# A change to a kernel

A Trainium2 kernel in raw Bass. Each change is traced through the code before it is run; then its result is given, and at the end why.

## The inputs

The reference program's inputs, by name, type and shape:

~~~text
x: float32 [64, 64, 128]
ctx_1024: float32 [64, 64, 128]
mask_Bx16xSxS2_ff0: float32 [64, 16, 64, 64]
L0_xattn_W_q: float32 [128, 256]
L0_xattn_W_k: float32 [128, 256]
L0_xattn_W_v: float32 [128, 128]
L0_xattn_W_o: float32 [128, 128]
L0_xattn_lambda_q1: float32 [16, 8]
L0_xattn_lambda_k1: float32 [16, 8]
L0_xattn_lambda_q2: float32 [16, 8]
L0_xattn_lambda_k2: float32 [16, 8]
L0_xattn_rms_scale: float32 [8]
L0_ffn_expert_sel: float32 [32, 128]
L0_ffn_keys: float32 [32, 128, 64]
L0_ffn_values: float32 [32, 64, 128]
~~~

## The kernel

This version passes the check below. Parts that the changes do not touch are left out, as marked.

~~~python
from contextlib import ExitStack
import concourse.bass as bass
from concourse import mybir
ALU = mybir.AluOpType
ACT = mybir.ActivationFunctionType
AX = mybir.AxisListType
F32 = mybir.dt.float32
F16 = mybir.dt.float16
BF16 = mybir.dt.bfloat16
I32 = mybir.dt.int32
P = 128
B, S, D = 64, 64, 128
H, DH = 16, 8
E, F, TOPK = 32, 64, 4
LAMBDA_INIT = 0.8
EPS = 1e-5
QK_SCALE = DH ** -0.5
NT = B * S // P
NG = 4
NU = NT * NG
HP = H // 2
NC = 8
TC = NT // NC
CW = TC * P
FT = E * F // P
EPT = P // F
KW, VW = E * F, FT * D
PIECE = 640
OW = 2 * HP * 2 * 9
RSQRT_MAGIC = float(0x5F3759DF)
HIDE = -3.0e38
NOMATCH = 3.0e38
DOWN_LAG = 4
SHIFT_LAG = 2
EXP_LAG = 3
TURN_LAG = 4
SPLIT_LAG = 5
PLAIN = 3
PLAIN_LAG = 6
PV_LAG = 7
OUT_LAG = 8
TB = 4
NB = NT // TB
def some(v):
    return not isinstance(v, int) or v > 0
def unit(i, e, g, lag):
    back, g2 = divmod(g - lag, NG)
    return i + back, (e + back) % TB, g2
def tile(i, e, ahead):
    return i + ahead, (e + ahead) % TB
def has(c, ahead):
    return not isinstance(c, int) or 0 <= c + ahead < NC
def real(i):
    return not isinstance(i, int) or 0 <= i < NT
def xattn_ffn(nc, x, ctx_in, mask, W_q, W_k, W_v, W_o, lq1, lk1, lq2, lk2, rms_scale,
              expert_sel, keys, values, out):
    with ExitStack() as stack:
        def sb(name, shape, dt=F32):
            return stack.enter_context(nc.sbuf_tensor(name, shape, dt))
        def sem(name):
            return stack.enter_context(nc.semaphore(name))
        ident = sb("ident", [P, P])
        ident_h = sb("ident_h", [P, P], F16)
        ident_bf = sb("ident_bf", [P, P], BF16)
        head_cols = sb("head_cols", [P, NG])
# ... lines 66 to 103 left out
        k_lo = [sb(f"k_lo{e}", [P, 2, P], F16) for e in range(2)]
        qm_hi = [sb(f"qm_hi{e}", [P, 4, NG, S], F16) for e in range(2)]
        qm_lo = [sb(f"qm_lo{e}", [P, 4, NG, S], F16) for e in range(2)]
        v_hi = [sb(f"v_hi{e}", [P, HP, 2, 2, 9], F16) for e in range(TB)]
# ... lines 108 to 143 left out
        bank = [stack.enter_context(nc.psum_tensor(f"bank{r}", [P, 512], F32)) for r in range(8)]
        sc_ps, pt_ps, o_ps, m_ps, m2_ps = bank[0:2], bank[2:4], bank[4:6], bank[6], bank[7]
        w_ps, y_ps, h_ps, g_ps, t_ps = bank[0], (bank[1], bank[6]), bank[2:4], bank[4:6], bank[7]
        x_in = [sem("x_in0"), sem("x_in1")]
# ... lines 148 to 214 left out
        y_turned = sem("y_turned")
        y_sum = sem("y_sum")
        stored = sem("stored")
        dve_seq = sem("dve_seq")
        h_done = sem("h_done")
        g_done = sem("g_done")
        relu_done = sem("relu_done")
        gated = sem("gated")
        gh_high = sem("gh_high")
        gh_low = sem("gh_low")
        used = sem("used")
        x_v = x.rearrange("b s d -> (b s) d").rearrange("(i p) d -> p i d", p=P)
        out_v = out.rearrange("b s d -> (b s) d").rearrange("(i p) d -> p i d", p=P)
        ctx_v = ctx_in.rearrange("b s d -> (b s) d").rearrange("(i p) d -> p i d", p=P)
        mask_v = mask.rearrange("b (n j) q k -> (j q) b n k", j=2)
        X0 = 4
        N_W = 16 * 3
        N_LAM = 16 * 4
        N_EW = 16 * 2
        N_WP = 16 * (2 * 2 * HP)
        block = stack.enter_context(nc.Block())
        @block.sync
        def _(sp):
            def load_mask(i, e):
                for b in range(2):
                    sp.dma_start(mask_sb[e][:, :, :, b, :].rearrange("p g r k -> p (g r) k"),
                                 mask_v[:, 2 * i + b]).then_inc(mask_in[e], 16)
            def load_ctx(i, e):
                sp.dma_start(ctx_sb[e][:, :], ctx_v[:, i, :]).then_inc(ctx_in_s[e], 16)
            def next_loads(i, e):
                if real(i + 2):
                    if some(i - 1):
                        sp.wait_ge(tr_done, i - 1)
                    load_ctx(i + 2, (e + 2) % TB)
                if some(i - 1):
                    sp.wait_ge(masked, NG * (i - 1))
                load_mask(i, e % 2)
            sp.dma_start(x_all[:, 0:X0, :], x_v[:, 0:X0, :]).then_inc(x_in[0], 16)
            load_ctx(0, 0)
            sp.dma_start(wq_raw[:, :], W_q).then_inc(w_in, 16)
            sp.dma_start(wk_raw[:, :], W_k).then_inc(w_in, 16)
            sp.dma_start(wv[:, :], W_v).then_inc(w_in, 16)
            load_ctx(1, 1)
            sp.dma_start(sel_rows[:, :], expert_sel).then_inc(sel_in, 16)
            next_loads(0, 0)
            sp.dma_start(x_all[:, X0:NT, :], x_v[:, X0:NT, :]).then_inc(x_in[1], 16)
            next_loads(1, 1)
            for a in range(4):
                src = (lq1, lk1, lq2, lk2)[a].rearrange("(o h) d -> o (h d)", o=1)
                sp.dma_start(lam_in[:, a, :], src.to_broadcast([P, H * DH])).then_inc(lam_in_s, 16)
            sp.dma_start(ew[:, 0:KW].rearrange("d (e f) -> d e f", e=E),
                         keys.rearrange("e d f -> d e f")).then_inc(ew_in, 16)
            sp.dma_start(ew[:, KW:].rearrange("p (t d) -> p t d", t=FT),
                         values.rearrange("(t e) f d -> (e f) t d", e=EPT)).then_inc(ew_in, 16)
            for i in range(2, 7):
                next_loads(i, i % TB)
            next_loads(7, 3)
            with sp.Fori(2, NB - 1) as t:
                for e in range(TB):
                    next_loads(TB * t + e, e)
            for b in range(2):
                for hp in range(HP):
                    r0 = (HP * b + hp) * DH
                    src = W_o.rearrange("(hp j d) n -> hp d j n", j=2, d=DH)[hp]
                    sp.dma_start(wo_raw[r0:r0 + DH, :, :], src).then_inc(wp_in, 16)
                    sp.dma_start(rms_col[r0:r0 + DH, :],
                                 rms_scale.rearrange("(d o) -> d o", o=1)).then_inc(wp_in, 16)
                next_loads(NT - TB + b, b)
            for e in range(2, TB):
                next_loads(NT - TB + e, e)
        @block.gpsimd
        def _(pool):
            nc.gpsimd.memset(ident[:, :], 0.0).then_inc(ident0, 1)
            pool.wait_ge(ident0, 1)
            nc.gpsimd.affine_select(out=ident[:, :], in_=ident[:, :], compare_op=ALU.not_equal, fill=1.0,
                                    base=0, pattern=[[-1, P]], channel_multiplier=1).then_inc(ident_ok, 1)
            for e in range(TB):
                nc.gpsimd.memset(v_lo[e][:, :, :, :, :], 0.0).then_inc(v_init, 1)
                nc.gpsimd.memset(v_hi[e][:, :, :, :, :], 0.0).then_inc(v_init, 1)
            pool.wait_ge(v_init, 2 * TB)
            for e in range(TB):
                for b in range(2):
                    r = slice(64 * b, 64 * b + 64)
                    nc.gpsimd.memset(v_hi[e][r, :, :, b, 8:9].rearrange("p n j v -> p (n j) v"), 1.0).then_inc(v_init, 1)
            def weights_low(t, cols):
                pool.wait_ge(ew_hi_ok, t)
                nc.gpsimd.tensor_tensor(ew_lo[:, cols], ew[:, cols], ew_hi[:, cols], ALU.subtract).then_inc(ew_lo_ok, 1)
            pool.wait_ge(heads_ok, 1)
            def one_head(i, e, h):
                if not real(i):
                    return
                pool.wait_ge(qk_lo, 2 * i + 1)
                if some(i - 1):
                    pool.wait_ge(scored, NG * (i - 1))
                kept = head_cols[:, :].unsqueeze(1).unsqueeze(3).to_broadcast([P, 2, NG, S])
                src = q_lo[e % 2][:, h * P:(h + 1) * P].rearrange("p (n s) -> p n s", n=2).unsqueeze(2)
                nc.gpsimd.tensor_tensor(qm_lo[e % 2][:, 2 * h:2 * h + 2, :, :], src.to_broadcast([P, 2, NG, S]), kept,
                                        ALU.mult).then_inc(qm_lo_ok, 1)
            def shift(i, e, g):
                if not real(i):
                    return
                pool.wait_ge(maxed, NG * i + g + 1)
                pr = prob[4 * (e % 2) + g][:, :, :, :].rearrange("p a b k -> p (a b) k")
                nc.gpsimd.tensor_tensor(pr, pr, rowmax[g][:, :].unsqueeze(2).to_broadcast([P, 8, S]),
                                        ALU.subtract).then_inc(shifted, 1)
            def plain_low(i, e):
                if not real(i):
                    return
                pool.wait_ge(plain, i + 1)
                nc.gpsimd.tensor_tensor(p_lo[PLAIN][:, :, :].rearrange("p a k -> p (a k)"), p_t[e % 2][:, :],
                                        p_hi[PLAIN][:, :, :].rearrange("p a k -> p (a k)"),
                                        ALU.subtract).then_inc(low_p, 1)
            def heads(c, part):
                os_c = os_all[:, bass.ts(c, TC), :].rearrange("p i (n v) -> p (i n) v", v=9)
                if part < 2:
                    pool.wait_ge(inv_done, c + 1)
                    if some(c):
                        pool.wait_ge(on_done, c)
                    half = slice(P // 2 * part, P // 2 * part + P // 2)
                    inv = linv[:, :, :].rearrange("p n h -> p (n h)")[:, half].unsqueeze(2).to_broadcast([P, P // 2, 8])
                    nc.gpsimd.tensor_tensor(om[:, :, :, :].rearrange("p n h v -> p (n h) v")[:, half, :],
                                            os_c[:, half, 0:8], inv, ALU.mult).then_inc(pool_own, 1)
                if part == 2:
                    pool.wait_ge(pool_own, 3 * c + 2)
                    nc.gpsimd.tensor_tensor(oc[:, :, :], om[:, :, 0, :], om[:, :, 1, :], ALU.subtract).then_inc(pool_own, 1)
                if part == 3:
                    pool.wait_ge(pool_own, 3 * c + 3)
                    nc.gpsimd.tensor_tensor(osq[:, :, :], oc[:, :, :], oc[:, :, :], ALU.mult).then_inc(sq_done, 1)
            def scale_heads(c):
                pool.wait_ge(rr_done, c + 1)
                if some(c):
                    pool.wait_ge(otr_done, c)
                nc.gpsimd.tensor_tensor(on[:, :, :], oc[:, :, :],
                                        sq_y[:, 0:64].unsqueeze(2).to_broadcast([P, 64, 8]),
                                        ALU.mult).then_inc(on_done, 1)
            def low_hidden(c, f):
                n = FT * c + f
                pool.wait_ge(gh_high, n + 1)
                if some(n - 7):
                    pool.wait_ge(used, n - 7)
                nc.gpsimd.tensor_tensor(gh_lo[f % 8][:, :], ghid[f % 4][:, :], gh_hi[f % 8][:, :],
                                        ALU.subtract).then_inc(gh_low, 1)
            def chunk(c):
                for f in range(FT):
                    low_hidden(c, f)
                    if f == 6 and has(c, 2):
                        scale_heads(c + 2)
                    if 11 <= f < 15 and has(c, 3):
                        heads(c + 3, f - 11)
            def head_start(k):
                for c, first in enumerate((4, 13, 24)):
                    if first <= k < first + 4:
                        heads(c, k - first)
                if k == 12:
                    scale_heads(0)
                if k == 19:
                    scale_heads(1)
            def tile_steps(i, e, last=False):
                for g in range(NG):
                    if g == 3:
                        one_head(*tile(i, e, 1), 1)
                    shift(*unit(i, e, g, SHIFT_LAG))
                    i2, e2, g2 = unit(i, e, g, PLAIN_LAG)
                    if g2 == PLAIN:
                        plain_low(i2, e2)
                    if g == 2:
                        one_head(*tile(i, e, 1), 0)
                    if last:
                        head_start(i * NG + g - (NT - TB) * NG)
            one_head(0, 0, 0)
            one_head(0, 0, 1)
            for e in range(TB):
                tile_steps(e, e)
            with pool.Fori(1, NB - 1) as t:
                for e in range(TB):
                    tile_steps(TB * t + e, e)
                    if e == 0:
                        weights_low(t, bass.ts(t - 1, PIECE))
            weights_low(NB - 1, slice(PIECE * (NB - 2), KW + VW))
            for e in range(TB + 3):
                tile_steps(NT - TB + e, e % TB, True)
            pool.wait_ge(pv_done, NU)
            chunk(0)
            with pool.Fori(0, NC // 2 - 2) as u:
                chunk(2 * u + 1)
                chunk(2 * u + 2)
            for c in range(NC - 3, NC):
                chunk(c)
        @block.tensor
        def _(pe):
            def pre_turn_waits(i, e, nth):
                if not real(i):
                    return
                pe.wait_ge(xn_ready, i + 1)
                pe.wait_ge(ctx_in_s[e], 16 * nth)
                if some(i):
                    pe.wait_ge(v_lo_out, 2 * i)
            def pre_turn(i, e):
                if not real(i):
                    return
                pe.transpose(m_ps[:, 0:P], xn[e % 2][:, :], ident[:, :])
                pe.transpose(m_ps[:, P:2 * P], ctx_sb[e][:, :], ident[:, :]).then_inc(tr_done, 1)
            def project_waits(i):
                if not real(i):
                    return
                pe.wait_ge(xt_ready, i + 1)
                if some(i):
                    pe.wait_ge(qk_lo, 2 * i)
            def project_v(i, e):
                if not real(i):
                    return
                pe.matmul(m_ps[:, 2 * P:3 * P], xc_t[e % 2][:, 1, :], wv[:, :], start=True,
                          stop=True, skip_group_check=True).then_inc(vp_done, 1)
            def project_qk(i, e):
                if not real(i):
                    return
                for h in range(2):
                    pe.matmul(m2_ps[:, h * P:(h + 1) * P], wq[:, h, :], xc_t[e % 2][:, 0, :], start=(h == 0), stop=True,
                              skip_group_check=True)
                for h in range(2):
                    mm = pe.matmul(m2_ps[:, (2 + h) * P:(3 + h) * P], wk[:, h, :], xc_t[e % 2][:, 1, :],
                                   start=False, stop=True, skip_group_check=True)
                mm.then_inc(qk_done, 1)
            def scores(i, e, g):
                if not real(i):
                    return
                n = NG * i + g
                if g == 0:
                    pe.wait_ge(qm_hi_ok, NG * (i + 1))
                    pe.wait_ge(qm_lo_ok, 2 * i + 2)
                    pe.wait_ge(qk_lo, 2 * i + 2)
                if some(n - 1):
                    pe.wait_ge(masked, n - 1)
                if True:
                    pe.matmul(sc_ps[g % 2][:, 0:256], ident_h[:, :], qm_hi[e % 2][:, 0:2, :, :].rearrange("p n j s -> p (n j s)")[:, 0:256],
                              start=True, stop=True, skip_group_check=True)
                rows = slice(32 * g, 32 * g + 32)
                for p in range(2):
                    for h in range(2):
                        for b in range(2):
                            o = ((p * 2 + h) * 2 + b) * S
                            for a, (ql, kl) in enumerate(((qm_hi, k_hi), (qm_hi, k_lo), (qm_lo, k_hi))):
                                mm = pe.matmul(sc_ps[g % 2][:, o:o + S],
                                               ql[e % 2][rows, 2 * h + b, 2 * p:2 * p + 2, :].rearrange("p j s -> p (j s)"),
                                               kl[e % 2][rows, h, b * S:b * S + S],
                                               start=(o == 0 and a == 0), stop=(a == 2), skip_group_check=True)
                mm.then_inc(scored, 1)
            def turn(i, e, g):
                if not real(i):
                    return
                n = NG * i + g
                pe.wait_ge(exped, n + 1)
                if g == 1 and some(i):
                    pe.wait_ge(plain, i)
                if g == 0 and some(i):
                    pe.wait_ge(low_v, (NG - 1) * i)
                if g >= 2:
                    pe.wait_ge(low_v, (NG - 1) * i + g - 1)
                for a in range(4):
                    mm = pe.transpose(pt_ps[g % 2][:, a * P:(a + 1) * P],
                                      prob[4 * (e % 2) + g][:, a, :, :].rearrange("p b k -> p (b k)"), ident[:, :])
                mm.then_inc(turned, 1)
            def attend(i, e, g):
                if not real(i):
                    return
                if g == PLAIN:
                    pe.wait_ge(low_p, i + 1)
                else:
                    pe.wait_ge(low_v, (NG - 1) * i + g + 1)
                if g == 0:
                    pe.wait_ge(v_lo_out, 2 * i + 2)
                pair = 2 * i + g // 2
                if g % 2 == 0 and some(pair - 1):
                    pe.wait_ge(o_out, 2 * (pair - 1))
                for p in range(2):
                    for h in range(2):
                        o = (((g % 2) * 2 + p) * 2 + h) * 36
                        for a, (pt, v) in enumerate(((p_hi, v_hi), (p_hi, v_lo), (p_lo, v_hi))):
                            mm = pe.matmul(o_ps[g // 2][:, o:o + 36], pt[g][:, 2 * p + h, :],
                                           v[e][:, 2 * g + p, :, :, :].rearrange("p j b v -> p (j b v)"),
                                           start=(g % 2 == 0 and o == 0 and a == 0), stop=(a == 2),
                                           skip_group_check=True)
                mm.then_inc(pv_done, 1)
            def turn_selectors():
                pe.wait_ge(sel_in, 16)
                pe.transpose(o_ps[0][:, 0:E], sel_rows[:, :], ident[0:E, 0:E]).then_inc(sel_turned, 1)
            def turn_heads(c):
                pe.wait_ge(on_done, c + 1)
                if some(c):
                    pe.wait_ge(lg_out, 2 * c)
                for ii in range(TC):
                    mm = pe.transpose(t_ps[:, ii * P:(ii + 1) * P],
                                      on[:, 16 * ii:16 * ii + 16, :].rearrange("p n v -> p (n v)"), ident[:, :])
                mm.then_inc(otr_done, 1)
            def project_out(c, ps=w_ps):
                pe.wait_ge(ot_out, c + 1)
                if some(c - 2):
                    pe.wait_ge(y_sum, c - 2)
                pe.nop(nofuse=True)
                for b in range(2):
                    r = slice(64 * b, 64 * b + 64)
                    for ii in range(TC):
                        for j in range(2):
                            mm = pe.matmul(ps[r, ii * P:(ii + 1) * P],
                                           o_t[r, ii * P + 64 * j:ii * P + 64 * j + 64], wo[r, j, :],
                                           start=(j == 0 and ii == 0), stop=(j == 1), skip_group_check=True)
                mm.then_inc(wo_done, 1)
            def turn_norm(c):
                pe.wait_ge(fn_done, TC * (c + 1))
                if some(c):
                    pe.wait_ge(gt_out, c)
                for ii in range(TC):
                    mm = pe.transpose(t_ps[:, ii * P:(ii + 1) * P], fn[:, ii, :], ident[:, :])
                mm.then_inc(ftr_done, 1)
            def logits(c, r):
                pe.wait_ge(fnl_out, c + 1)
                for ii in range(TC):
                    for a, (xs, ws) in enumerate(((fn_hi, sel_hi), (fn_hi, sel_lo), (fn_lo, sel_hi))):
                        mm = pe.matmul(t_ps[:, ii * E:(ii + 1) * E], xs[r][:, ii * P:(ii + 1) * P], ws[:, :],
                                       start=(ii == 0 and a == 0), stop=(a == 2), skip_group_check=True)
                mm.then_inc(lg_done, 1)
            def turn_gates(c):
                pe.wait_ge(parts_done, c + 1)
                tb = t_ps[:, :].bitcast(BF16)
                for ii in range(TC):
                    mm = pe.transpose(tb[0:96, ii * P:(ii + 1) * P],
                                      gpart[:, ii, :, :].rearrange("p a e -> p (a e)"), ident_bf[:, :])
                mm.then_inc(gtr_done, 1)
            def hidden(c, r, f):
                n = FT * c + f
                if some(n - 1):
                    pe.wait_ge(relu_done, n - 1)
                for a, (ws, xs) in enumerate(((keys_hi, fn_hi), (keys_hi, fn_lo), (keys_lo, fn_hi))):
                    mm = pe.matmul(h_ps[f % 2][:, :], ws[:, f * P:(f + 1) * P], xs[r][:, :], start=(a == 0),
                                   stop=(a == 2))
                mm.then_inc(h_done, 1)
            def spread_gate(c, r, f):
                n = FT * c + f
                if f == 0:
                    pe.wait_ge(gt_out, c + 1)
                if some(n - 1):
                    pe.wait_ge(gated, n - 1)
                pe.matmul(g_ps[f % 2][:, :], spread[:, f * P:(f + 1) * P], gate_t[r][:, :], start=True,
                          stop=True).then_inc(g_done, 1)
            def down(c, r, f):
                n = FT * c + f
                pe.wait_ge(gh_low, n + 1)
                for a, (ws, xs) in enumerate(((values_hi, gh_hi), (values_hi, gh_lo), (values_lo, gh_hi))):
                    mm = pe.matmul(y_ps[r][:, :], ws[:, f * P:(f + 1) * P], xs[f % 8][:, :],
                                   start=(f == 0 and a == 0), stop=(f == FT - 1 and a == 2))
                mm.then_inc(used, 1)
            def turn_y(c):
                pe.wait_ge(y_out, c + 1)
                if has(c, 2):
                    pe.wait_ge(res_done, 2 * (c + 3))
                for ii in range(TC):
                    mm = pe.transpose(w_ps[:, ii * P:(ii + 1) * P], y_t[:, ii * P:(ii + 1) * P], ident[:, :])
                mm.then_inc(y_turned, 1)
            def chunk(c, r):
                for f in range(FT):
                    hidden(c, r, f)
                    if f >= DOWN_LAG:
                        down(c, r, f - DOWN_LAG)
                    elif has(c, -1):
                        down(c - 1, 1 - r, FT + f - DOWN_LAG)
                    if f == 5 and has(c, -1):
                        turn_y(c - 1)
                    if f == 8 and has(c, 1):
                        turn_norm(c + 1)
                    if f == 11 and has(c, 1):
                        logits(c + 1, 1 - r)
                    if f == 13 and has(c, 2):
                        turn_heads(c + 2)
                    if f == 14 and has(c, 2):
                        project_out(c + 2)
                    if f == 15 and has(c, 1):
                        turn_gates(c + 1)
                    spread_gate(c, r, f)
            def head_start(k):
                if k == 13:
                    pe.wait_ge(qk_lo, 2 * NT)
                    turn_heads(0)
                if k == 14:
                    pe.wait_ge(wo_ok, 1)
                    pe.wait_ge(v_lo_out, 2 * NT)
                    project_out(0, m_ps)
                if k == 18:
                    turn_norm(0)
                if k == 20:
                    logits(0, 0)
                if k == 22:
                    pe.wait_ge(masked, NU)
                    turn_heads(1)
                if k == 23:
                    project_out(1)
                if k == 25:
                    turn_gates(0)
            def tile_steps(i, e, turns, last=False):
                for g in range(NG):
                    scores(i, e, g)
                    turn(*unit(i, e, g, TURN_LAG))
                    if g == 1:
                        pre_turn_waits(*tile(i, e, 2), turns + (e + 2) // TB + 1)
                    if g == 2:
                        project_waits(i + 2)
                    attend(*unit(i, e, g, PV_LAG))
                    if g == 1:
                        pre_turn(*tile(i, e, 2))
                    if g == 2:
                        project_v(*tile(i, e, 2))
                    if g == 3:
                        project_qk(*tile(i, e, 2))
                    if last:
                        head_start(i * NG + g - (NT - TB) * NG)
# ... lines 629 to 649 left out
            for e in range(TB + 3):
                tile_steps(NT - TB + e, e % TB, NB - 1, True)
            pe.wait_ge(ew_lo_ok, NB - 1)
            pe.wait_ge(spread_ok, 3)
# ... lines 654 to 667 left out
        def _(act):
# ... lines 669 to 678 left out
            def pre_turn_out(i, e):
                if not real(i):
                    return
                act.wait_ge(tr_done, i + 1)
                if some(i - 1):
                    act.wait_ge(qk_done, i - 1)
                    act.wait_ge(vp_done, i - 1)
                nc.scalar.copy(xc_t[e % 2][:, :, :].rearrange("p a t -> p (a t)"), m_ps[:, 0:2 * P]).then_inc(xt_ready, 1)
            def qk_high(i, e):
                if not real(i):
                    return
                act.wait_ge(qk_done, i + 1)
                if some(i - 1):
                    act.wait_ge(scored, NG * (i - 1))
                    act.wait_ge(qk_lo, 2 * (i - 1))
                nc.scalar.mul(q_hi[e % 2][:, :], m2_ps[:, 0:2 * P], QK_SCALE).then_inc(qk_hi, 1)
                nc.scalar.copy(k_hi[e % 2][:, :, :].rearrange("p h t -> p (h t)"), m2_ps[:, 2 * P:4 * P]).then_inc(qk_hi, 1)
            def one_head(i, e, j):
                if not real(i):
                    return
                act.wait_ge(qk_hi, 2 * i + 1)
                if some(i - 1):
                    act.wait_ge(scored, NG * (i - 1))
                nc.scalar.activation(qm_hi[e % 2][:, :, j, :], q_hi[e % 2][:, :].rearrange("p (n s) -> p n s", n=4),
                                     ACT.Copy, scale=head_cols[:, j:j + 1]).then_inc(qm_hi_ok, 1)
            def v_high(i, e):
                if not real(i):
                    return
                act.wait_ge(vp_done, i + 1)
                if some(i - 3):
                    act.wait_ge(pv_done, NG * (i - 3))
                elif i == 0:
                    act.wait_ge(v_init, 4 * TB)
                for b in range(2):
                    r = slice(64 * b, 64 * b + 64)
                    nc.scalar.copy(v_hi[e][r, :, :, b, 0:8].rearrange("p n j v -> p (n j) v"),
                                   m_ps[r, 2 * P:3 * P].rearrange("p (n v) -> p n v", v=DH)).then_inc(v_hi_out, 1)
            def exponent(i, e, g):
                if not real(i):
                    return
                act.wait_ge(shifted, NG * i + g + 1)
                pr = prob[4 * (e % 2) + g][:, :, :, :].rearrange("p a b k -> p (a b k)")
                nc.scalar.activation(pr, pr, ACT.Exp).then_inc(exped, 1)
            def high_part(i, e, g):
                if not real(i):
                    return
                n = NG * i + g
                act.wait_ge(turned, n + 1)
                if some(n - 3):
                    act.wait_ge(pv_done, n - 3)
                nc.scalar.copy(p_hi[g][:, :, :].rearrange("p a k -> p (a k)"), pt_ps[g % 2][:, :]).then_inc(high, 1)
                if g == PLAIN:
                    if some(i - 1):
                        act.wait_ge(low_p, i - 1)
                    nc.scalar.copy(p_t[e % 2][:, :], pt_ps[g % 2][:, :]).then_inc(plain, 1)
            def sums_out(i, e, g):
                if not real(i):
                    return
                m = g // 2
                act.wait_ge(pv_done, NG * i + g + 1)
                for j in range(2):
                    r = slice(64 * j, 64 * j + 64)
                    src = o_ps[m][r, 0:288].rearrange("p (n v) -> p n v", v=36)[:, :, 18 * j:18 * j + 18]
                    dst = os_all[r, bass.ds(i, 1), :].rearrange("p i (b n v) -> p (i n) b v", b=2, v=9)
                    nc.scalar.copy(dst[:, 8 * m:8 * m + 8, :, :],
                                   src.rearrange("p n (b v) -> p n b v", b=2)).then_inc(o_out, 1)
            def weights_high(cols):
                nc.scalar.copy(ew_hi[:, cols], ew[:, cols]).then_inc(ew_hi_ok, 1)
            def heads_out(c):
                act.wait_ge(otr_done, c + 1)
                if some(c):
                    act.wait_ge(wo_done, c)
                nc.scalar.copy(o_t[:, :], t_ps[:, :]).then_inc(ot_out, 1)
            def norm_out(c, r):
                act.wait_ge(ftr_done, c + 1)
                if some(c - 1):
                    act.wait_ge(h_done, FT * (c - 1))
                nc.scalar.copy(fn_hi[r][:, :], t_ps[:, :]).then_inc(fnh_out, 1)
            def logits_out(c):
                act.wait_ge(lg_done, c + 1)
                if some(c):
                    act.wait_ge(parts_done, c)
                src = t_ps[:, 0:TC * E]
                nc.scalar.activation(sig[:, :, :].rearrange("p i e -> p (i e)"), src, ACT.Exp, scale=-1.0).then_inc(lg_out, 1)
                nc.scalar.copy(logit[:, :, :].rearrange("p i e -> p (i e)"), src).then_inc(lg_out, 1)
            def gates_out(c, r):
                act.wait_ge(gtr_done, c + 1)
                if some(c - 1):
                    act.wait_ge(g_done, FT * (c - 1))
                nc.scalar.copy(gate_t[r][:, :], t_ps[:, :].bitcast(BF16)[0:96, 0:CW]).then_inc(gt_out, 1)
            def relu(c, f):
                n = FT * c + f
                act.wait_ge(h_done, n + 1)
                if some(n - 3):
                    act.wait_ge(gated, n - 3)
                nc.scalar.activation(hid[f % 4][:, :], h_ps[f % 2][:, :], ACT.Relu).then_inc(relu_done, 1)
            def high_hidden(c, f):
                n = FT * c + f
                act.wait_ge(gated, n + 1)
                if some(n - 7):
                    act.wait_ge(used, n - 7)
                    act.wait_ge(gh_low, n - 7)
                nc.scalar.copy(gh_hi[f % 8][:, :], ghid[f % 4][:, :]).then_inc(gh_high, 1)
            def y_copy(c, r):
                act.wait_ge(used, FT * c + FT)
                nc.scalar.copy(y_t[:, :], y_ps[r][:, :]).then_inc(y_out, 1)
            def store(c):
                act.wait_ge(y_sum, c + 1)
                act.dma_start(out_v[:, bass.ts(c, TC), :], x_all[:, bass.ts(c, TC), :]).then_inc(stored, 16)
# ... lines 788 to 806 left out
            def head_start(k):
                if k == 4:
                    act.wait_ge(wp_in, N_WP)
                    nc.scalar.mul(rms_scaled[:, :], rms_col[:, :], 1.0 - LAMBDA_INIT).then_inc(rms_ok, 1)
                if k == 5:
                    act.wait_ge(rms_ok, 1)
                    nc.scalar.activation(wo[:, :, :], wo_raw[:, :, :], ACT.Copy, scale=rms_scaled[:, 0:1]).then_inc(wo_ok, 1)
                if k == 14:
                    heads_out(0)
                if k == 18:
                    norm_out(0, 0)
                if k == 20:
                    logits_out(0)
                if k == 22:
                    heads_out(1)
                if k == 25:
                    gates_out(0, 0)
            def tile_steps(i, e, last=False):
                for g in range(NG):
                    if g == 2:
                        pre_turn_out(*tile(i, e, 2))
                    exponent(*unit(i, e, g, EXP_LAG))
                    high_part(*unit(i, e, g, SPLIT_LAG))
                    if g == 0:
                        qk_high(*tile(i, e, 1))
                    if g in (1, 2):
                        one_head(*tile(i, e, 1), 2 * g - 2)
                        one_head(*tile(i, e, 1), 2 * g - 1)
                    if g == 3:
                        v_high(*tile(i, e, 2))
                    if g % 2 == 1:
                        sums_out(*unit(i, e, g, OUT_LAG))
                    if last:
                        head_start(i * NG + g - (NT - TB) * NG)
# ... lines 841 to 862 left out
            for e in range(TB + 3):
                tile_steps(NT - TB + e, e % TB, True)
            act.wait_ge(pv_done, NU)
            chunk(0, 0)
# ... lines 867 to 876 left out
        def _(dve):
            own = [0]
            class Own:
                def add(self, ins):
                    own[0] += 1
                    ins.then_inc(dve_own, 1)
                def wait(self):
                    dve.wait_ge(dve_own, own[0])
                def __call__(self, ins):
                    self.add(ins)
                    self.wait()
            class Chain(Own):
                SEQ = 37
                def __init__(self, c):
                    self.base, self.n = c * self.SEQ, 0
                def add(self, ins):
                    self.n += 1
                    ins.then_inc(dve_seq, 1)
                def wait(self):
                    dve.wait_ge(dve_seq, self.base + self.n)
            one = Own()
            dve.wait_ge(ident_ok, 1)
            nc.vector.tensor_reduce(head_cols[:, :], ident[:, :].rearrange("p (g j d) -> p j g d", g=NG, j=NG),
                                    AX.XY, ALU.add).then_inc(heads_ok, 1)
            nc.vector.tensor_copy(ident_h[:, :], ident[:, :]).then_inc(consts_ok, 1)
            def root_estimate(ch, v, y):
                ch(nc.vector.tensor_scalar(y.bitcast(I32), v.bitcast(I32), -0.5, RSQRT_MAGIC, ALU.mult, ALU.add))
            def newton(ch, v, y, w, done=None):
                ch(nc.vector.tensor_tensor(w, y, y, ALU.mult))
                ch(nc.vector.scalar_tensor_tensor(out=w, in0=w, scalar=-0.5, in1=v, op0=ALU.mult, op1=ALU.mult))
                ins = nc.vector.scalar_tensor_tensor(out=y, in0=w, scalar=1.5, in1=y, op0=ALU.add, op1=ALU.mult)
                if done:
                    ins.then_inc(done, 1)
                else:
                    ch(ins)
            def moments(ch, st, mn, vr, tm):
                ch.add(nc.vector.tensor_tensor(tm, st[:, :, 1], st[:, :, 4], ALU.subtract))
                ch.add(nc.vector.tensor_tensor(mn, st[:, :, 1], st[:, :, 4], ALU.add))
                ch.add(nc.vector.tensor_tensor(vr, st[:, :, 2], st[:, :, 5], ALU.add))
                ch.wait()
                ch.add(nc.vector.tensor_tensor(tm, tm, tm, ALU.mult))
                ch.add(nc.vector.tensor_scalar(mn, mn, 0.5, None, ALU.mult))
                ch.wait()
                ch(nc.vector.scalar_tensor_tensor(out=vr, in0=tm, scalar=float(D) / 4, in1=vr,
                                                  op0=ALU.mult, op1=ALU.add))
            def x_roots(a, b):
                return var[:, a:b], rstd[:, a:b], tmp[:, a:b]
            def x_moments(a, b):
                moments(one, stats[:, a:b, :], mean[:, a:b], var[:, a:b], tmp[:, a:b])
                one(nc.vector.tensor_scalar(var[:, a:b], var[:, a:b], 1.0 / D, EPS, ALU.mult, ALU.add))
                root_estimate(one, *x_roots(a, b)[0:2])
            def norm_x(i, e):
                if not real(i):
                    return
                if some(i - 1):
                    dve.wait_ge(tr_done, i - 1)
                nc.vector.tensor_scalar(xn[e % 2][:, :], x_all[:, i, :], mean[:, bass.ds(i, 1)], rstd[:, bass.ds(i, 1)],
                                        ALU.subtract, ALU.mult).then_inc(xn_ready, 1)
            dve.wait_ge(x_in[0], 16)
            def x_stats(a, b):
                for i in range(a, b):
                    nc.vector.bn_stats(stats[:, i, :], x_all[:, i, :]).then_inc(dve_own, 1)
                own[0] += b - a
# ... lines 940 to 942 left out
            for _ in range(3):
                newton(one, *x_roots(0, X0))
            norm_x(0, 0)
            norm_x(1, 1)
# ... lines 947 to 960 left out
            def v_low(i, e):
                if not real(i):
                    return
                dve.wait_ge(v_hi_out, 2 * i + 2)
                if some(i - 3):
                    dve.wait_ge(pv_done, NG * (i - 3))
                for b in range(2):
                    r = slice(64 * b, 64 * b + 64)
                    nc.vector.tensor_tensor(v_lo[e][r, :, :, b, 0:8].rearrange("p n j v -> p (n j) v"),
                                            m_ps[r, 2 * P:3 * P].rearrange("p (n v) -> p n v", v=DH),
                                            v_hi[e][r, :, :, b, 0:8].rearrange("p n j v -> p (n j) v"),
                                            ALU.subtract).then_inc(v_lo_out, 1)
            def add_mask(i, e, g, nth):
# ... lines 974 to 982 left out
                nc.vector.tensor_tensor(prob[4 * (e % 2) + g][:, :, :, :].rearrange("p (r h) b k -> p r h (b k)", r=2),
                                        sc_ps[g % 2][:, :].rearrange("p (r h k) -> p r h k", r=2, h=2),
                                        m, ALU.add).then_inc(masked, 1)
            def row_max(i, e, g):
                if not real(i):
                    return
                n = NG * i + g
                dve.wait_ge(masked, n + 1)
                if some(n - 3):
                    dve.wait_ge(shifted, n - 3)
                nc.vector.tensor_reduce(rowmax[g][:, :], prob[4 * (e % 2) + g][:, :, :, :].rearrange("p a b k -> p (a b) k"),
                                        AX.X, ALU.max).then_inc(maxed, 1)
            def low_part(i, e, g):
                if not real(i) or g == PLAIN:
                    return
                dve.wait_ge(high, NG * i + g + 1)
                nc.vector.tensor_tensor(p_lo[g][:, :, :].rearrange("p a k -> p (a k)"), pt_ps[g % 2][:, :],
                                        p_hi[g][:, :, :].rearrange("p a k -> p (a k)"),
                                        ALU.subtract).then_inc(low_v, 1)
            def lambda_sums():
                dve.wait_ge(lam_in_s, N_LAM)
                for a in range(2):
                    one(nc.vector.tensor_tensor(lam_prod[:, a, :], lam_in[:, 2 * a, :], lam_in[:, 2 * a + 1, :], ALU.mult))
                nc.vector.tensor_reduce(lam_sum[:, :, :].rearrange("p a h -> p (a h)"),
                                        lam_prod[:, :, :].rearrange("p a (h d) -> p (a h) d", d=DH),
                                        AX.X, ALU.add).then_inc(lam_sums, 1)
            def lambdas():
                dve.wait_ge(lam_exps, 1)
                one(nc.vector.tensor_tensor(lam_all[:, :], lam_exp[:, 0, :], lam_exp[:, 1, :], ALU.subtract))
                one(nc.vector.tensor_scalar(lam_all[:, :], lam_all[:, :], LAMBDA_INIT, None, ALU.add))
                for j in range(2):
                    r = slice(64 * j, 64 * j + 64)
                    for b in range(2):
                        one(nc.vector.tensor_copy(lam[r, b, :], lam_all[r, :].rearrange("p (n j) -> p n j", j=2)[:, :, j]))
            def selectors_low():
                dve.wait_ge(sel_hi_ok, 1)
                nc.vector.tensor_tensor(sel_lo[:, :], o_ps[0][:, 0:E], sel_hi[:, :], ALU.subtract).then_inc(sel_lo_ok, 1)
            def inverse_sums(c):
                if some(c):
                    dve.wait_ge(sq_done, c)
                os_c = os_all[:, bass.ts(c, TC), :].rearrange("p i (n v) -> p (i n) v", v=9)
                nc.vector.reciprocal(linv[:, :, :].rearrange("p n h -> p (n h)").unsqueeze(2),
                                     os_c[:, :, 8:9]).then_inc(inv_own, 1)
                dve.wait_ge(inv_own, c + 1)
                lv = linv[:, :, 1].rearrange("p (i n) -> p i n", i=TC)
                lm = lam[:, :, :].rearrange("p b n -> p (b n)").unsqueeze(1).to_broadcast([P, TC, 2 * HP])
                nc.vector.tensor_tensor(lv, lv, lm, ALU.mult).then_inc(inv_done, 1)
            def mean_squares(c, ch):
                dve.wait_ge(sq_done, c + 1)
                if some(c):
                    dve.wait_ge(on_done, c)
                ch(nc.vector.tensor_reduce(sq_v[:, 0:64], osq[:, :, :], AX.X, ALU.add))
                ch.add(nc.vector.tensor_scalar(sq_v[:, 0:64], sq_v[:, 0:64], 1.0 / DH, EPS, ALU.mult, ALU.add))
            def residual(c, ps=w_ps):
                dve.wait_ge(wo_done, c + 1)
                for b in range(2):
                    r = slice(64 * b, 64 * b + 64)
                    xr = x_all[r, bass.ts(c, TC), :].rearrange("p i d -> p (i d)")
                    nc.vector.tensor_tensor(xr, xr, ps[r, :], ALU.add).then_inc(res_done, 1)
            def token_stats(c, ch):
                dve.wait_ge(res_done, 2 * (c + 1))
                dve.nop(nofuse=True)
                for ii in range(TC):
                    ch.add(nc.vector.bn_stats(fstats[:, ii, :], x_all[:, bass.ds(c * TC + ii, 1), :].rearrange("p i d -> p (i d)")))
                ch.wait()
            def variances(c, ch):
                ch(nc.vector.tensor_scalar(sq_v[:, 64:64 + TC], fvar[:, :], 1.0 / D, EPS, ALU.mult, ALU.add))
            def normalise(c):
                dve.wait_ge(rr_done, c + 2)
                if some(c):
                    dve.wait_ge(ftr_done, c)
                for ii in range(TC):
                    nc.vector.tensor_scalar(fn[:, ii, :], x_all[:, bass.ds(c * TC + ii, 1), :].rearrange("p i d -> p (i d)"),
                                            fmean[:, ii:ii + 1], sq_y[:, 64 + ii:65 + ii],
                                            ALU.subtract, ALU.mult).then_inc(fn_done, 1)
            def norm_low(c, r):
                dve.wait_ge(fnh_out, c + 1)
                if some(c - 1):
                    dve.wait_ge(h_done, FT * (c - 1))
                nc.vector.tensor_tensor(fn_lo[r][:, :], t_ps[:, :], fn_hi[r][:, :], ALU.subtract).then_inc(fnl_out, 1)
            def sigmoid(c, ch):
                dve.wait_ge(lg_out, 2 * c + 2)
                ch(nc.vector.tensor_scalar(sig[:, :, :], sig[:, :, :], 1.0, None, ALU.add))
                ch.add(nc.vector.reciprocal(sig[:, :, :], sig[:, :, :]))
            def choose(c, ch):
                for ii in range(TC):
                    ch.add(nc.vector.max(top8[:, ii, :], logit[:, ii, :]))
                ch.wait()
                ch(nc.vector.memset(top8[:, :, TOPK:8], NOMATCH))
                dve.nop(nofuse=True)
                for ii in range(TC):
                    ch.add(nc.vector.match_replace(rest[:, ii, :], top8[:, ii, :], logit[:, ii, :], HIDE))
                ch.wait()
            def gate_parts(c, ch):
                ch(nc.vector.scalar_tensor_tensor(out=gate[:, :, :].rearrange("p i e -> p (i e)"),
                                                  in0=rest[:, :, :].rearrange("p i e -> p (i e)"), scalar=HIDE,
                                                  in1=sig[:, :, :].rearrange("p i e -> p (i e)"),
                                                  op0=ALU.is_equal, op1=ALU.mult))
                if some(c):
                    dve.wait_ge(gtr_done, c)
                ch(nc.vector.tensor_copy(gpart[:, :, 0, :], gate[:, :, :]))
                ch(nc.vector.tensor_tensor(gate[:, :, :], gate[:, :, :], gpart[:, :, 0, :], ALU.subtract))
                ch(nc.vector.tensor_copy(gpart[:, :, 1, :], gate[:, :, :]))
                nc.vector.tensor_tensor(gpart[:, :, 2, :], gate[:, :, :], gpart[:, :, 1, :], ALU.subtract).then_inc(parts_done, 1)
            def apply_gate(c, f):
                n = FT * c + f
                dve.wait_ge(relu_done, n + 1)
                dve.wait_ge(g_done, n + 1)
                if some(n - 3):
                    dve.wait_ge(gh_low, n - 3)
                nc.vector.tensor_tensor(ghid[f % 4][:, :], g_ps[f % 2][:, :], hid[f % 4][:, :], ALU.mult).then_inc(gated, 1)
            def final_add(c):
                dve.wait_ge(y_turned, c + 1)
                xc = x_all[:, bass.ts(c, TC), :].rearrange("p i d -> p (i d)")
                nc.vector.tensor_tensor(xc, xc, w_ps[:, :], ALU.add).then_inc(y_sum, 1)
            def chunk(c, r):
                ch = Chain(c)
                cols = slice(0, 64 + TC) if has(c, 2) else slice(64, 64 + TC)
                roots = sq_v[:, cols], sq_y[:, cols], sq_w[:, cols]
                for f in range(FT):
                    apply_gate(c, f)
                    if f == 0 and has(c, 1):
                        token_stats(c + 1, ch)
                    if f == 1 and has(c, 2):
                        mean_squares(c + 2, ch)
                    if f == 2 and has(c, 1):
                        moments(ch, fstats, fmean[:, :], fvar[:, :], ftmp[:, :])
                    if f == 3 and has(c, 1):
                        variances(c + 1, ch)
                        root_estimate(ch, *roots[0:2])
                    if f in (3, 4) and has(c, 1):
                        newton(ch, *roots)
                    if f == 5 and has(c, 1):
                        newton(ch, *roots, rr_done)
                    if f == 6 and has(c, 1):
                        normalise(c + 1)
                    if f == 7 and has(c, -1):
                        final_add(c - 1)
                    if f == 9 and has(c, 1):
                        norm_low(c + 1, 1 - r)
                    if f == 10 and has(c, 3):
                        inverse_sums(c + 3)
                    if f == 11 and has(c, 1):
                        sigmoid(c + 1, ch)
                    if f == 12 and has(c, 1):
                        choose(c + 1, ch)
                    if f == 13 and has(c, 1):
                        gate_parts(c + 1, ch)
                    if f == 14 and has(c, 2):
                        residual(c + 2)
                assert not has(c, 2) or ch.n == Chain.SEQ, ch.n
            def first_start(k):
                if k == 0:
                    dve.wait_ge(x_in[1], 16)
                if k < 4:
                    x_stats(X0 + k * (NT - X0) // 4, X0 + (k + 1) * (NT - X0) // 4)
                if k == 4:
                    dve.wait_ge(dve_own, own[0])
                    x_moments(X0, NT)
                if 5 <= k < 8:
                    newton(one, *x_roots(X0, NT))
                if k == 10:
                    lambda_sums()
                if k == 14:
                    lambdas()
            head_roots = sq_v[:, 0:64], sq_y[:, 0:64], sq_w[:, 0:64]
            roots = sq_v[:, :], sq_y[:, :], sq_w[:, :]
            def head_start(k):
                if k == 3:
                    inverse_sums(0)
                if k == 8:
                    mean_squares(0, one)
                    one.wait()
                    root_estimate(one, *head_roots[0:2])
                if k in (9, 10):
                    newton(one, *head_roots)
                if k == 11:
                    newton(one, *head_roots, rr_done)
                if k == 12:
                    inverse_sums(1)
                if k == 15:
                    residual(0, m_ps)
                if k == 16:
                    token_stats(0, one)
                    moments(one, fstats, fmean[:, :], fvar[:, :], ftmp[:, :])
                    mean_squares(1, one)
                    variances(0, one)
                    root_estimate(one, *roots[0:2])
                if k == 17:
                    newton(one, *roots)
                    newton(one, *roots)
                    newton(one, *roots, rr_done)
                    normalise(0)
                if k == 19:
                    norm_low(0, 0)
                if k == 21:
                    sigmoid(0, one)
                if k == 22:
                    choose(0, one)
                if k == 23:
                    gate_parts(0, one)
                if k == 24:
                    inverse_sums(2)
                if k == 24:
                    residual(1)
            def tile_steps(i, e, nth, beside=None):
                for g in range(NG):
                    if g == 0:
                        norm_x(*tile(i, e, 2))
                        v_low(*tile(i, e, 1))
                    if g in (1, 2):
                        qk_low(*tile(i, e, 1), g - 1)
                    add_mask(i, e, g, nth)
                    row_max(*unit(i, e, g, 1))
                    low_part(*unit(i, e, g, SPLIT_LAG))
                    if beside:
                        beside((i * NG + g) if i < TB else i * NG + g - (NT - TB) * NG)
            v_low(0, 0)
            qk_low(0, 0, 0)
            qk_low(0, 0, 1)
            selectors_low()
            for e in range(TB):
                tile_steps(e, e, e // 2 + 1, first_start)
            with dve.Fori(1, NB - 1) as t:
                for e in range(TB):
                    tile_steps(TB * t + e, e, 2 * t + e // 2 + 1)
            for e in range(TB + 3):
                tile_steps(NT - TB + e, e % TB, 2 * (NB - 1) + e // 2 + 1, head_start)
            dve.wait_ge(turned, NU)
            chunk(0, 0)
            with dve.Fori(0, NC // 2 - 2) as u:
                chunk(2 * u + 1, 1)
                chunk(2 * u + 2, 0)
            for c in range(NC - 3, NC):
                chunk(c, c % 2)
            final_add(NC - 1)
_INS = ['x', 'ctx_1024', 'mask_Bx16xSxS2_ff0', 'L0_xattn_W_q', 'L0_xattn_W_k', 'L0_xattn_W_v', 'L0_xattn_W_o',
        'L0_xattn_lambda_q1', 'L0_xattn_lambda_k1', 'L0_xattn_lambda_q2', 'L0_xattn_lambda_k2',
        'L0_xattn_rms_scale', 'L0_ffn_expert_sel', 'L0_ffn_keys', 'L0_ffn_values']
_OUTS = [((B, S, D), 'float32')]
def kernel(**inputs):
    import numpy as _np
    import concourse.bacc as _bacc
    from concourse import mybir as _mybir
    from concourse.bass_utils import run_bass_kernel_spmd as _run
    nc = _bacc.Bacc("TRN2", target_bir_lowering=False, num_devices=1)
    arrays, args = {}, []
    for name in _INS:
        a = _np.ascontiguousarray(inputs[name])
        arrays[f"in_{name}_dram"] = a
        args.append(nc.dram_tensor(f"in_{name}_dram", a.shape, _mybir.dt.from_np(a.dtype), kind="ExternalInput").ap())
    for i, (shape, dtype) in enumerate(_OUTS):
        dt = _mybir.dt.from_np(_np.dtype(dtype))
        args.append(nc.dram_tensor(f"out_{i}_dram", shape, dt, kind="ExternalOutput").ap())
    xattn_ffn(nc, *args)
    r = _run(nc, [arrays], core_ids=[0])
    return r.results[0]["out_0_dram"]
~~~

## The check

Each version is built for the chip and then run in the instruction-level simulator with its race detector on. The run must end, and the outputs must be finite and agree with the reference within bounds. A version can fail by a data race, a semaphore race, a deadlock, NaN or inf, wrong values, a read of memory that it has not written, or a refusal by the build. The simulator fills memory that was never written with NaN and refuses most reads of bytes that still belong to an earlier tile.

## Change 1, to the kernel above

~~~diff
--- before.py
+++ after.py
@@ -362,9 +362,9 @@
                     if 11 <= f < 15 and has(c, 3):
                         heads(c + 3, f - 11)
             def head_start(k):
-                for c, first in enumerate((4, 13, 24)):
-                    if first <= k < first + 4:
-                        heads(c, k - first)
+                for c, ks in enumerate(((3, 4, 5, 7), (12, 13, 15, 16), (24, 25, 26, 27))):
+                    if k in ks:
+                        heads(c, ks.index(k))
                 if k == 12:
                     scale_heads(0)
                 if k == 19:
@@ -1152,6 +1152,7 @@
                     inverse_sums(0)
                 if k == 8:
                     mean_squares(0, one)
+                if k == 9:
                     one.wait()
                     root_estimate(one, *head_roots[0:2])
                 if k in (9, 10):
@@ -1162,8 +1163,9 @@
                     inverse_sums(1)
                 if k == 15:
                     residual(0, m_ps)
+                if k == 15:
+                    token_stats(0, one)
                 if k == 16:
-                    token_stats(0, one)
                     moments(one, fstats, fmean[:, :], fvar[:, :], ftmp[:, :])
                     mean_squares(1, one)
                     variances(0, one)
~~~

### Trace

1. Hunks in order.
 - Pool `head_start`: the `heads` parts move. c=0 goes from k=4,5,6,7 to 3,4,5,7; c=1 from 13–16 to 12,13,15,16; c=2 from 24–27 to 24–27. Touched: `os_all`, `linv`, `om`, `oc`, `osq`; semaphores `inv_done`, `on_done`, `pool_own`, `sq_done`.
 - DVE k=8/9: `one.wait()` and `root_estimate(one, *head_roots[0:2])` move to k=9; `mean_squares(0, one)` stays at 8. Touched: `sq_v`, `sq_y`, `dve_own`.
 - DVE k=15/16: `token_stats(0, one)` moves from 16 to 15, behind `residual(0, m_ps)`. Touched: `x_all`, `fstats`, `res_done`, `dve_own`.

2. Pool, c=0, k=3. `heads(0, 0)` runs `pool.wait_ge(inv_done, c + 1)`, so inv_done >= 1. `some(0)` is false, so there is no `on_done` wait. The increment comes from DVE `inverse_sums(0)` at k=3, after that step's `add_mask`, `row_max` and `low_part`. Could DVE need something Pool has not issued yet? `row_max` at step n treats unit n-1 and waits `shifted` >= n-4. Pool's `shift(*unit(i, e, g, SHIFT_LAG))` at step n stands before `head_start` and has reached unit n-2, a count of n-1. `inverse_sums(0)` itself waits only on `inv_own`. On the printed lines no cycle forms at k=3.

3. c=0, remaining parts. Part 1 at k=4 has the same waits. Part 2 at k=5 waits `pool_own` >= 2, raised by parts 0 and 1. Part 3 at k=7 waits >= 3, raised by part 2, then raises `sq_done` to 1. Part 3 stays at k=7, so DVE's `mean_squares(0, one)` at k=8 finds it as before. Operands are SBUF only, legal on Pool.

4. DVE k=8/9. `mean_squares` ends with `ch.add(tensor_scalar(sq_v...))` and no wait. Does anything between k=8 and k=9 read `sq_v`? The printed `row_max` and `low_part` do not; the body of `add_mask` is partly left out. At k=9 `one.wait()` waits `dve_own` at `own[0]`, which covers the add, before `root_estimate` reads `sq_v`. Then `newton(one, *head_roots)` at k=9 follows `root_estimate` in the text, and `root_estimate` goes through `ch(...)` and waits. The read-after-write gaps are covered by semaphores, which the Trainium skill requires even on one Vector engine.

5. k=11 of DVE: `newton(one, *head_roots, rr_done)` gives `rr_done` = 1. Its source chain is complete from step 4.

6. Pool, c=1, k=12. In `head_start(12)` the loop comes first: `ks` for c=1 is (12, 13, 15, 16), so `heads(1, 0)` is issued at index 0. Its lines are `pool.wait_ge(inv_done, 2)` and, since `some(1)` is true, `pool.wait_ge(on_done, 1)`. The first is met: DVE `inverse_sums(1)` at k=12 needs `sq_done` >= 1, reached at k=7. Who raises `on_done` to 1? The only printed increment is in `scale_heads`: `ALU.mult).then_inc(on_done, 1)`. Its first call is `if k == 12: scale_heads(0)`, which stands after the loop, in the same Pool stream. No `scale_heads` call precedes it: `chunk` runs only after all tile steps. So `on_done` is 0 when the wait is reached, and the instruction that would raise it is behind the wait. Before the change, `heads(1, 0)` fell at k=13, after `scale_heads(0)` at 12. Each engine runs its own instruction stream, so the wait holds Pool there for good.

7. Is k=12 really run? `head_start(i * NG + g - (NT - TB) * NG)` with i = NT-TB+3, g=0 gives 12. The loop `for e in range(TB + 3)` reaches e=3. Yes, on every schedule.

8. Consequences: PE `turn_heads(0)` at k=13 waits `on_done` >= 1 and never passes. Pool issues no further `shift`, so ACT `exponent` and DVE `row_max` stall too.

9. The third hunk: `residual(0, m_ps)` raises `res_done` to 2, and `token_stats(0, one)` waits `res_done` >= 2 before reading `x_all`. It finishes with `ch.wait()`, so `moments` at k=16 reads completed `fstats`. This closes, though it lies beyond the stall: `residual(0)` waits `wo_done`, which depends on `turn_heads(0)`.

10. c=2 keeps 24–27, with `scale_heads(1)` at 19 ahead of its `on_done` >= 2 wait; no change.

11. Weighing: the DVE moves close through `dve_own` and `res_done`, and the early c=0 parts close through `inv_done`. The c=1 move puts a Pool wait on `on_done` ahead of its sole first increment in the same stream. That is certain on every schedule and no earlier fault was found. The forecast is a deadlock at Pool's k=12.

Verdict before the run: it deadlocks (chance of passing: 2 in 100).

### Result

The version deadlocked.

~~~text
DeadlockException: Deadlock detected!
simulate(): machine quiescent with 45 timeline(s) still parked — deadlock:
  core 0 I-3427: parked on SemWait { wait: SyncWait { sync_type: semaphore, id: 158, ant_name: Some("on_done"), wait_mode: sem_ge_imm, wait_value: Some(1), wait_reg: None }, receive_overhead_ns: 29 }
  core 0 I-3445: parked on DeviceAc
~~~

## Why change 1 failed

Another version passed the same check. Against the failing version:

~~~diff
--- before.py
+++ after.py
@@ -362,9 +362,9 @@
                     if 11 <= f < 15 and has(c, 3):
                         heads(c + 3, f - 11)
             def head_start(k):
-                for c, ks in enumerate(((3, 4, 5, 7), (12, 13, 15, 16), (24, 25, 26, 27))):
-                    if k in ks:
-                        heads(c, ks.index(k))
+                for c, first in enumerate((4, 13, 24)):
+                    if first <= k < first + 4:
+                        heads(c, k - first)
                 if k == 12:
                     scale_heads(0)
                 if k == 19:
@@ -445,9 +445,9 @@
                     pe.wait_ge(qk_lo, 2 * i + 2)
                 if some(n - 1):
                     pe.wait_ge(masked, n - 1)
-                if True:
-                    pe.matmul(sc_ps[g % 2][:, 0:256], ident_h[:, :], qm_hi[e % 2][:, 0:2, :, :].rearrange("p n j s -> p (n j s)")[:, 0:256],
-                              start=True, stop=True, skip_group_check=True)
+                pe.matmul(sc_ps[g % 2][:, 0:2 * P], ident_h[:, :],
+                          qm_hi[e % 2][:, 0, :, :].rearrange("p j s -> p (j s)"),
+                          start=True, stop=True, skip_group_check=True)
                 rows = slice(32 * g, 32 * g + 32)
                 for p in range(2):
                     for h in range(2):
@@ -1155,7 +1155,8 @@
                 if k == 9:
                     one.wait()
                     root_estimate(one, *head_roots[0:2])
-                if k in (9, 10):
+                    newton(one, *head_roots)
+                if k == 10:
                     newton(one, *head_roots)
                 if k == 11:
                     newton(one, *head_roots, rr_done)
@@ -1163,9 +1164,8 @@
                     inverse_sums(1)
                 if k == 15:
                     residual(0, m_ps)
-                if k == 15:
+                if k == 16:
                     token_stats(0, one)
-                if k == 16:
                     moments(one, fstats, fmean[:, :], fvar[:, :], ftmp[:, :])
                     mean_squares(1, one)
                     variances(0, one)
@@ -1185,7 +1185,6 @@
                     gate_parts(0, one)
                 if k == 24:
                     inverse_sums(2)
-                if k == 24:
                     residual(1)
             def tile_steps(i, e, nth, beside=None):
                 for g in range(NG):
~~~

The edit lets the Pool stream wait for its own later instruction. At k=12 the loop in `head_start` finds 12 in `(12, 13, 15, 16)` and runs `heads(1, 0)`. That emits `pool.wait_ge(inv_done, c + 1)`, which DVE can meet, then, as `some(1)` is true, `pool.wait_ge(on_done, c)` with value 1. The only printed increment of `on_done` is in `scale_heads`, first called by `if k == 12: scale_heads(0)`, written after the loop. The count therefore stays 0 and Pool stops.

The message reports a wait on `on_done` for 1 but not its engine. I-3427 is likely Pool's `heads(1, 0)` or PE's `turn_heads(0)`, which asks for the same value at k=13. Either way the missing increment is the same.

In the passing kernel the same wait stands, but `first` = 13 puts `heads(1, 0)` one step after `scale_heads(0)`. The repair's first hunk restores that order and cures the cycle.

The rule comes from the code and the Trainium skill's architecture overview: each engine has its own instruction stream, and an unmet semaphore wait holds the instructions behind it. A chip would hang as well (not run); the skill's debugging guide lists unsatisfiable waits as a cause of hangs.

The trace in hindsight. The forecast was right, and step 6 decided it: `heads(1, 0)` waits `on_done` >= 1 ahead of `scale_heads(0)`.

Step 8 is false in part: "Pool issues no further `shift`, so ACT `exponent` and DVE `row_max` stall too". With NU = 128, k=12 is step 124, and 123 shifts are issued by then. ACT does stop at k=14, where unit 123 needs 124. The first `row_max` to need 124 is unit 127, at k=16. DVE cannot get that far: at k=14 at the latest, `low_part` for unit 121 needs `high` at 122, and ACT's `high_part` for that unit stands behind the held `exponent`.

The result leaves the closure of step 9 untested, and the passing version puts `token_stats` back at k=16. That version keeps the `one.wait()` move and passes, which bears step 4 out. Step 4 notes that `add_mask` is partly left out.

To carry over. When a call is moved to an earlier step of a hand-made schedule, list every wait it carries and check that, for each semaphore raised by the same engine, the increment that brings it to the awaited count is still issued earlier, also within the same step.
